# A change to a kernel

A Trainium2 kernel in raw Bass. Each change is traced through the code before it is run; then its result is given, and at the end why.

## The inputs

The reference program's inputs, by name, type and shape:

~~~text
x: float32 [3125, 256]
src: int32 [100000]
dst: int32 [100000]
edge_attr_128: float32 [100000, 128]
edge_weight: float32 [100000]
edge_weight_n2: float32 [100000]
L0_gnn_W1: float32 [256, 256]
L0_gnn_W2: float32 [256, 256]
L1_gnn_Wn: float32 [256, 256]
L1_gnn_bn: float32 [256]
L1_gnn_We: float32 [256, 128]
L1_gnn_be: float32 [256]
L1_gnn_attn: float32 [1, 1, 256]
L2_gnn_gamma: float32 [256]
L2_gnn_beta: float32 [256]
L2_gnn_W_in: float32 [256, 256]
L2_gnn_b_in: float32 [256]
L2_gnn_W_out: float32 [256, 256]
L2_gnn_b_out: float32 [256]
L2_gnn_W_x2i: float32 [512, 512]
L2_gnn_b_x2i: float32 [512]
L2_gnn_W_h2h: float32 [256, 512]
L3_gnn_W_conv: float32 [256, 128]
L3_gnn_b_conv: float32 [128]
L3_gnn_W_lin: float32 [128, 64]
L3_gnn_b_lin: float32 [64]
L3_gnn_W_dec1: float32 [64, 128]
L3_gnn_b_dec1: float32 [128]
L3_gnn_W_dec2: float32 [128, 256]
L3_gnn_b_dec2: float32 [256]
~~~

## The kernel

This version passes the check below. Parts that the changes do not touch are left out, as marked.

~~~python
import concourse.bass as bass
from concourse import mybir
from contextlib import ExitStack
fp32 = mybir.dt.float32
bf16 = mybir.dt.bfloat16
i32 = mybir.dt.int32
fp32r = mybir.dt.float32r
ALU = mybir.AluOpType
ACT = mybir.ActivationFunctionType
AX = mybir.AxisListType
ds = bass.ds
N = 3125
# ... lines 13 to 15 left out
P = 125
NB = N // P
EC = E // P
L = 128
BUCKETS = NB * NB
HALF = NB // 5
G = 2 * HALF
RING = 4
PARTS = 5
W = G // PARTS
S = 128
NU = E // L + NB * HALF + 2 * NB
NG = -(-NU // 2)
NT = NG // RING + 1
NGA = (NT + 2) * RING
NUA = 2 * NGA
FILL, FILLS = 33, 8
NCA = HALF * (FILL * (-(-(NUA - FILL * FILLS) // FILL)) + FILL * FILLS)
NCW = -(-HALF * NUA // L) * L
F = 8
SRC, DST, WIN, WOUT, EDGE, PAIRS = range(6)
# ... lines 37 to 42 left out
UNROLL = 8
# ... lines 44 to 50 left out
class Steps:
    def __init__(self, sems, unroll, amount=1, i0=0, head=0):
        self.sems, self.unroll, self.amount, self.i0, self.head = sems, unroll, amount, i0, head
    def begin(self, eng):
        if self.i0 == 0:
            for sem in self.sems:
                eng.sem_inc(sem, self.head)
    def begin_with_dma(self, pool, k):
        if self.i0 == 0:
            for sem in self.sems:
                pool.dma_start(k["spare"][k["spare_rows"]:k["spare_rows"] + 1, :], k["ones"][0:1, :]).then_inc(sem, self.head)
                k["spare_rows"] += 1
    def from_turn(self, i0):
        return Steps(self.sems, self.unroll, self.amount, i0, self.head)
# ... lines 65 to 69 left out
    def after(self, eng, i, j):
        eng.wait_ge(self.sem(j), (self._count(i, j) + 1) * self.amount + self.head)
    def freed(self, eng, i, j):
        eng.wait_ge(self.sem(j), self._count(i, j) * self.amount + self.head)
class Chain:
    def __init__(self, eng, sem, start=0):
        self.eng, self.sem, self.start, self.n = eng, sem, start, 0
# ... lines 77 to 80 left out
class Scope:
# ... lines 82 to 92 left out
    def registers(self, eng, name):
        if (eng, name) not in self.regs:
            self.regs[eng, name] = [self.ctx.enter_context(eng.register(f"{self.tag}_{name}{n}")) for n in range(G)]
        return self.regs[eng, name]
    def steps(self, name, slots=2, unroll=5, amount=1, head=0):
        return Steps([self.sem(f"{name}{s}") for s in range(slots)], unroll, amount, head=head)
# ... lines 99 to 107 left out
def group_range(eng, k, d):
    g0 = eng.value_load(k["group_start"][0:1, ds(d, 1)], min_val=0, max_val=NG - 1)
    g1 = eng.value_load(k["group_start"][0:1, ds(d + 1, 1)], min_val=1, max_val=NG)
    return g0, g1
# ... lines 112 to 131 left out
class Ring:
    def __init__(self, s, parts):
        self.parts = parts
        self.buf = s.sb("ring", [L, RING, len(parts), G * S], bf16)
# ... lines 136 to 138 left out
    def on_sp(self, sp, k, read):
        hot = k["hot"]
        at = Offsets(sp, self.scope, "unit", k["unit_at"], NUA - 1)
        def load(j):
            for u, unit in enumerate(at.pair()):
                for n, part in enumerate(self.parts):
                    sp.dma_start(self.buf[:, j % RING, n, HALF * S * u:HALF * S * u + HALF * S],
                                 hot[part][ds(unit, 1), :, :].rearrange("o p n -> (o p) n")).then_inc(self.landed[j % RING], 16)
# ... lines 147 to 175 left out
    def slot(self, r, n, c0, c1):
        return self.buf[:, ds(r, 1), n, :].rearrange("p a (c n) -> p (a c) n", n=S)[:, c0:c1, 0:P]
C = 8
GP = E // (C * P)
def phase_count(nc, k, src, dst, w_in, w_out, we, be, attn, A, B, X):
    ctx = ExitStack()
    with ctx:
# ... lines 183 to 210 left out
        hot, counted, m5ed, summed, grouped, prefixed, mined, flipped, spread, vdone = (
            a.sem(n) for n in ("hot", "counted", "m5ed", "summed", "grouped", "prefixed", "mined", "flipped", "spread", "vdone"))
# ... lines 213 to 217 left out
        with nc.Block() as block:
# ... lines 219 to 268 left out
            def _(dve):
# ... lines 270 to 289 left out
                for q in range(5):
# ... lines 291 to 296 left out
                    ins.then_inc(hot, 1)
# ... lines 298 to 313 left out
                dve.wait_ge(summed, 1)
# ... lines 315 to 322 left out
                grp, first, starts = f["grp"], f["first"], f["starts"]
                chain(v.tensor_scalar(units[:, 1:2], f["length"][:, :], 0.5, 0.5, ALU.add, ALU.mult))
                chain(v.tensor_scalar(units[:, 1:2], units[:, 1:2], MAGIC, None, ALU.add))
                v.tensor_scalar(grp[:, :], units[:, 1:2], -MAGIC, None, ALU.add).then_inc(grouped, 1)
                chain(v.tensor_tensor_scan(inc[:, :], one25[:, :], most[:, :], 0.0, ALU.mult, ALU.add))
                chain(v.tensor_tensor(first[:, :], inc[:, :], most[:, :], ALU.subtract))
# ... lines 329 to 343 left out
                chain(v.tensor_scalar(first[:, :], first[:, :], starts[:, 1:2], None, ALU.add))
                chain(v.tensor_scalar(f["base"][:, :].rearrange("d (f j) -> d f j", f=HALF),
                                      first[:, :].unsqueeze(2).to_broadcast([NB, HALF, HALF]), float(L), -float(L * MID), ALU.mult, ALU.add))
# ... lines 347 to 367 left out
            def _(pe):
# ... lines 369 to 390 left out
                for q in range(5):
                    pe.wait_ge(hot, q + 1)
# ... lines 393 to 404 left out
                ins.then_inc(summed, 1)
                pe.wait_ge(grouped, 1)
# ... lines 407 to 411 left out
SLOT, KINDS = 4, 3
def phase_front(nc, k, edge_attr, A, X):
    ctx = ExitStack()
    with ctx:
# ... lines 416 to 433 left out
        words_in, hot = b.sb("words_in", [L, UNROLL, HALF, F]), b.sb("hot", [L, SLOT, 2, HALF * S], bf16)
        hot_of = hot[:, :, :, :].rearrange("l r t (c n) -> l r t c n", n=S)
        left_in, left_out = b.sb("left_in", [L, HALF, S]), b.sb("left_out", [L, HALF, S])
# ... lines 437 to 483 left out
        with nc.Block() as block:
            @block.sync
            def _(sp):
# ... lines 487 to 508 left out
                with sp.Fori(0, turns) as i:
                    for j in range(UNROLL):
# ... lines 511 to 514 left out
                        for t in (SRC, DST):
                            sp.dma_start(k["hot"][t][ds(u, 1)].rearrange("o p n -> (o p) n"), hot[:, j % SLOT, t, :]
# ... lines 517 to 528 left out
            def _(dve):
# ... lines 530 to 577 left out
                def turn(chain, i, first, last):
                    for u in range(4):
# ... lines 580 to 583 left out
                        if not (first and u == 0):
                            pick(chain, i - (u == 0), (u - 1) % 4)
                        if u == 1 and not first:
# ... lines 587 to 625 left out
                iou, first = f["iou"], f["first"]
                firstv, bounds = f["firstv"], f["starts"]
                chain(v.tensor_scalar(firstv[:, :], first[:, :], bounds[:, 3:4], None, ALU.add))
# ... lines 629 to 634 left out
                chain(v.tensor_tensor(ended[:, :], ended[:, :], first[:, 0:1], ALU.add))
                chain(v.tensor_scalar(begun, iou[0:NB, :], ended[:, :], None, ALU.is_ge))
                chain(v.scalar_tensor_tensor(begun, iou[0:NB, :], first[:, 0:1], begun, ALU.is_ge, ALU.subtract))
                dve.sem_inc(needed, 1)
                chain(v.tensor_tensor(starts[:, 0:NB * HALF].rearrange("d (e f) -> d e f", f=HALF),
                                      first[:, :].unsqueeze(1).to_broadcast([NB, NB, HALF]),
# ... lines 641 to 643 left out
                chain(v.memset(hot[:, :, :, :], 0.0))
# ... lines 645 to 665 left out
                for sem, head in ((outs, SLOT), (tabled, 1)):
                    dve.sem_inc(sem, head)
# ... lines 668 to 688 left out
                chain(v.tensor_scalar(ended[:, :], f["starts"][:, 3:4], first[:, 0:1], f["length"][:, :], ALU.add, ALU.add))
# ... lines 690 to 705 left out
            def _(act):
# ... lines 707 to 732 left out
                def turn(i, first):
                    for u in range(4):
                        high(i, u)
                        if not (first and u < 2):
# ... lines 737 to 739 left out
                        if not (first and u < 1):
# ... lines 741 to 752 left out
                def widen(u):
# ... lines 754 to 756 left out
                    nc.scalar.copy(left_in[:, :, :].rearrange("p c n -> p (c n)"),
                                   hot[:, ds(u % SLOT, 1), SRC, :].rearrange("p a n -> p (a n)")).then_inc(cast, 1)
# ... lines 759 to 777 left out
                for sem, head in ((stored[0], 32), (stored[1], 32), (cast, SLOT), (moved, 2), (kept, UNROLL - AHEAD)):
                    act.sem_inc(sem, head)
# ... lines 780 to 800 left out
            def _(pe):
# ... lines 802 to 837 left out
                def turn(i, first, last):
                    for u in range(4):
# ... lines 840 to 843 left out
                        if not (first and u == 0):
# ... lines 845 to 868 left out
                for sem, head in ((counted_in, SLOT), (summed_in, 1), (summed_out, 1)):
                    pe.sem_inc(sem, head)
                def step(b, n, i, u0, u1, following):
# ... lines 872 to 876 left out
                    with pe.Fori(u0, u1) as u:
                        pe.wait_ge(hots, u + 1)
                        for c in range(HALF):
                            src, dst = (hot[:, ds(u % SLOT, 1), t, c * S:c * S + w].rearrange("p a n -> p (a n)") for t, w in ((SRC, S), (DST, ONE + 1)))
# ... lines 881 to 903 left out
                for g in range(GP):
                    i, h = g // 2, g % 2
                    pool.wait_ge(placed, 2 * (g // 2) + 2 + HEAD)
                    pool.wait_ge(staged, g + 1 + HEAD)
                    if g >= 2:
                        pool.wait_ge(sent[h], 16 * C * i)
                    pool.sem_inc(progress, 1)
                    for j in range(C):
                        nc.gpsimd.indirect_dma_start(
                            slots, bass.IndirectOffsetOnAxis(index[:, C * g + j:C * g + j + 1], 0),
                            stage[:, C * g + j, :], None).then_inc(sent[h], 16)
                for h in range(2):
                    pool.wait_ge(sent[h], 16 * C * (GP // 2))
                    pool.sem_inc(progress, 1)
        clear_semaphores(nc, b)
def phase_heavy(nc, k):
    ctx = ExitStack()
    with ctx:
        s = Scope(nc, ctx, "hvy")
        degree, flag, before = (s.sb(n, [P, NB]) for n in ("degree", "flag", "before"))
        triangle, place = s.sb("triangle", [P, P]), s.sb("place", [P, NB])
        steps, chosen = s.sb("steps", [P, NB]), s.sb("chosen", [P, NB, HEAVY])
        pb, pi = s.ps("pb", [128, 512]), s.ps("pi", [128, 512])
        consts, summed, prefixed, picked, found, chain_sem = (
            s.sem(n) for n in ("consts", "summed", "prefixed", "picked", "found", "chain"))
        with nc.Block() as block:
            @block.gpsimd
            def _(pool):
                nc.gpsimd.memset(triangle[:, :], 1.0).then_inc(consts, 1)
                nc.gpsimd.iota(place[:, :], [[1, NB]], 0, NB, allow_small_or_imprecise_dtypes=True).then_inc(consts, 1)
                nc.gpsimd.iota(steps[:, :], [[L * NB, NB]], 0, 0, allow_small_or_imprecise_dtypes=True).then_inc(consts, 1)
                pool.wait_ge(consts, 3)
                nc.gpsimd.affine_select(out=triangle[:, :], in_=triangle[:, :], compare_op=ALU.is_gt, fill=0.0, base=0,
                                        pattern=[[1, P]], channel_multiplier=-1).then_inc(consts, 1)
            @block.vector
            def _(dve):
                v, chain = nc.vector, Chain(dve, chain_sem)
                chain(v.tensor_reduce(degree[:, :], k["outd"][:, :, :].rearrange("p d b -> p b d"), AX.X, ALU.add))
                chain(v.tensor_scalar(flag[:, :], degree[:, :], float(EXACT), None, ALU.is_gt))
                v.tensor_scalar(k["keep"][:, :], degree[:, :], float(EXACT), None, ALU.is_le)
                chain(v.tensor_tensor_scan(before[:, :], k["ones"][0:P, 0:NB], flag[:, :], 0.0, ALU.mult, ALU.add))
                dve.sem_inc(summed, 1)
                dve.wait_ge(prefixed, 1)
                chain(v.scalar_tensor_tensor(k["rank"][:, :], before[:, :], pb[0:P, 0:1], flag[:, :], ALU.add, ALU.mult))
                chain(v.tensor_scalar(k["rank"][:, :], k["rank"][:, :], -1.0, None, ALU.add))
                v.tensor_tensor(chosen[:, :, :], k["iota"][0:P, 0:HEAVY].unsqueeze(1).to_broadcast([P, NB, HEAVY]),
                                k["rank"][:, :].unsqueeze(2).to_broadcast([P, NB, HEAVY]), ALU.is_equal).then_inc(picked, 1)
                dve.wait_ge(found, 1)
                chain(v.tensor_scalar(k["heavy_at"][:, :], steps[0:HEAVY, :], pi[0:HEAVY, 0:1], None, ALU.add))
            @block.tensor
            def _(pe):
                pe.wait_ge(consts, 4)
                pe.wait_ge(summed, 1)
                nc.tensor.matmul(pb[0:P, 0:1], triangle[:, :], before[:, NB - 1:NB], start=True, stop=True).then_inc(prefixed, 1)
                pe.wait_ge(picked, 1)
                for b in range(NB):
                    ins = nc.tensor.matmul(pi[0:HEAVY, 0:1], chosen[:, b, :], place[:, b:b + 1], start=(b == 0), stop=(b == NB - 1))
                ins.then_inc(found, 1)
        clear_semaphores(nc, s)
def phase_logits(nc, k, logit, negated, scratch):
    ctx = ExitStack()
    with ctx:
        s = Scope(nc, ctx, "lm")
        hot, planes = s.sb("hot", [L, RING, G * S], bf16), s.sb("planes", [L, RING, G * L], bf16)
        node = s.sb("node", [L, 2, G * L], bf16)
        raised, top8, tops = s.sb("raised", [L, 2, G * P]), s.sb("top8", [L, G * P]), negated
        v3, rest, z = s.sb("v3", [P, NB, 3], bf16), s.sb("rest", [P, NB]), s.sb("z", [L, G])
        least, low, floor, ones = s.sb("least", [L, 2]), s.sb("low", [1, 4]), s.sb("floor", [L, 1]), s.sb("ones", [P, L])
        greatest, diag = s.sb("greatest", [P, NB]), scratch[:, :, 0:P]
        BLOCKS, BANKS = NCW // L, 4
        WRITES = -(-BLOCKS // BANKS)
        rows = s.sb("rows", [L, BLOCKS, L], bf16)
        iop = k["iop"]
        ps = s.ps("ps", [128, 4096])
        bank = (lambda q: ps[:, 512 * q:512 * q + 512])
        landed = [s.sem(f"landed{r}") for r in range(RING)]
        hot_landed, hot_arrived = [s.sem(f"hot_landed{r}") for r in range(RING)], s.sem("hot_arrived")
        arrived, flipped, copied, written = (s.sem(n) for n in ("arrived", "flipped", "copied", "written"))
        bounded, gathered, floored, cleared = (s.sem(n) for n in ("bounded", "gathered", "floored", "cleared"))
        split, chain_sem, sloped = s.sem("split"), s.sem("chain"), s.sem("sloped")
# ... lines 984 to 990 stand in the diff
                def load_planes(g, j):
                    sp.dma_start(planes[:, j % RING, :], k["src_rows"][ds(G * g, G), :].rearrange("c l -> (c l)").partition_broadcast(L)
                                 ).then_inc(landed[j % RING], 16)
                unit_at = Offsets(sp, s, "unit", k["unit_at"], NUA - 1)
                def load_hot(g, j):
                    unit_at.load(g)
                    for t, unit in enumerate(unit_at.pair()):
                        sp.dma_start(hot[:, j % RING, HALF * S * t:HALF * S * t + HALF * S],
                                     k["hot"][DST][ds(unit, 1), :, :].rearrange("o p n -> (o p) n")).then_inc(hot_landed[j % RING], 16)
                for b in range(BLOCKS):
                    if b % BANKS == BANKS - 1 or b == BLOCKS - 1:
                        b0 = b // BANKS * BANKS
                        sp.wait_ge(copied, b + 1)
                        sp.dma_start(k["src_rows"][b0 * L:(b + 1) * L, :].rearrange("(b c) l -> c b l", c=L), rows[:, b0:b + 1, :]
                                     ).then_inc(written, 16)
                load_hot(0, 0)
                sp.wait_ge(written, 16 * WRITES)
                for j in range(3):
                    load_planes(j, j)
                sp.wait_ge(landed[0], 16)
                sp.sem_inc(arrived, 1)
                def turn(i, last):
                    for j in range(RING):
                        g = RING * i + j
                        sp.wait_ge(expanded, g + 2)
                        sp.sem_inc(passed, 1)
                        load_planes(g + 3, j + 3)
# ... lines 1018 to 1023 stand in the diff
                        sp.wait_ge(hot_landed[j], 32 * i + 32)
                        sp.sem_inc(hot_arrived, 1)
                turns = full_turns_of(sp, k)
                with sp.Fori(0, turns) as i:
                    turn(i, False)
                turns = full_turns_of(sp, k)
                turn(turns, True)
                for j in range(1, 3):
                    sp.wait_ge(landed[j], 16 * turns + 32)
                    sp.sem_inc(arrived, 1)
            @block.vector
            def _(dve):
                v = nc.vector
                def expand(g):
                    dve.wait_ge(arrived, g + 1)
                    dve.wait_ge(looked, g + 1)
                    v.tensor_scalar(node[:, ds(g % 2, 1), :].rearrange("p a n -> p (a n)"),
                                    planes[:, ds(g % RING, 1), :].rearrange("p a n -> p (a n)"), iop[:, :], None, ALU.is_equal
                                    ).then_inc(expanded, 1)
                def total(chain, g):
                    dve.wait_ge(looked, g + 3)
                    chain(v.tensor_reduce(z[:, :], ps[:, ds((g % PZ) * 512, 3 * G)].rearrange("p (c t) -> p c t", t=3), AX.X, ALU.add))
                    dve.sem_inc(summed, 1)
                    at = logit[:, ds(G * g, G)]
                    v.scalar_tensor_tensor(at, z[:, :], floor[:, :], at, ALU.subtract, ALU.add).then_inc(ready, 1)
                def slope(t, parts):
                    chain(v.tensor_scalar(t, t, floor[0:parts, :], None, ALU.add))
                    chain(v.scalar_tensor_tensor(t, t, 0.01, t, ALU.mult, ALU.max))
# ... lines 1052 to 1062 stand in the diff
                chain(v.tensor_reduce(least[0:P, 0:1], k["hs"][:, :], AX.X, ALU.min))
                v.tensor_reduce(least[:, 1:2], k["words"][:, :, 1], AX.X, ALU.min).then_inc(bounded, 1)
                values = k["hs"][:, :]
                chain(v.tensor_copy(v3[:, :, 0], values))
                chain(v.tensor_tensor(rest[:, :], values, v3[:, :, 0], ALU.subtract))
                chain(v.tensor_copy(v3[:, :, 1], rest[:, :]))
                chain(v.tensor_tensor(rest[:, :], rest[:, :], v3[:, :, 1], ALU.subtract))
                v.tensor_copy(v3[:, :, 2], rest[:, :]).then_inc(split, 1)
                dve.wait_ge(gathered, 1)
                chain(v.tensor_reduce(low[:, 0:2], bank(7)[0:1, 0:2 * L].rearrange("p (t l) -> p t l", t=2), AX.X, ALU.min))
# ... lines 1073 to 1079 stand in the diff
                total(chain, 0)
                expand(2)
                dve.wait_ge(ready, 1)
                total(chain, 1)
                n = chain.n
                dve.sem_inc(passed, 1)
                def step(g, first):
                    chain = Chain(dve, chain_sem, n + g)
                    expand(g + 3)
                    dve.wait_ge(ready, g + 2)
                    total(chain, g + 2)
                    greater(g, first)
                    assert chain.n == 1
                with dve.Fori(0, NB) as d:
                    g0, g1 = group_range(dve, k, d)
                    dve.wait_ge(joined, d + 1)
                    dve.sem_inc(passed, 1)
# ... lines 1097 to 1103 stand in the diff
                with dve.Fori(g1, turns_of(dve, k) * RING) as g:
                    dve.wait_ge(looked, g + 4)
                    dve.sem_inc(expanded, 1)
                    dve.wait_ge(looked, g + 5)
                    dve.sem_inc(summed, 1)
                    dve.sem_inc(ready, 1)
                    dve.wait_ge(lifted, g + 4)
                    dve.sem_inc(grouped, 1)
                turns = turns_of(dve, k)
                dve.wait_ge(lifted, turns * RING + 3)
                chain = Chain(dve, sloped)
                slope(logit, L)
                dve.wait_ge(turned, 1)
                v.tensor_reduce(greatest[:, :], ps[0:P, 0:NB * L].rearrange("p (b l) -> p b l", l=L), AX.X, ALU.max).then_inc(ended, 1)
                dve.wait_ge(ended, 1)
                slope(greatest[:, :], P)
                for b in range(NB):
                    ins = v.tensor_scalar(diag[:, b, :], k["ident"][0:P, 0:P], greatest[:, b:b + 1], -1.0, ALU.mult, ALU.mult)
                ins.then_inc(ended, 1)
                dve.wait_ge(turned, 2)
                v.tensor_copy(negated, ps[:, 0:NB * L].rearrange("p (b l) -> p b l", l=L)[:, :, 0:P]).then_inc(ended, 1)
                dve.wait_ge(ended, 3)
            @block.scalar
            def _(act):
                for b in range(BLOCKS):
                    act.wait_ge(flipped, b + 1)
                    nc.scalar.copy(rows[:, b, :], bank(b % BANKS)[:, 0:L]).then_inc(copied, 1)
                act.sem_inc(lifted, 3)
                with act.Fori(0, turns_of(act, k)) as i:
                    for j in range(RING):
# ... lines 1134 to 1141 stand in the diff
            @block.gpsimd
            def _(pool):
                nc.gpsimd.memset(ones[:, :], 1.0).then_inc(cleared, 1)
            @block.tensor
            def _(pe):
                t_ = nc.tensor
                for b in range(BLOCKS):
                    if b >= BANKS:
                        pe.wait_ge(copied, b - BANKS + 1)
                    t_.transpose(bank(b % BANKS)[:, 0:L], k["words"][:, b * L:(b + 1) * L, 0], k["ident"][:, :]).then_inc(flipped, 1)
                pe.wait_ge(bounded, 1)
                for t in range(2):
                    ins = t_.transpose(bank(7)[0:1, L * t:L * t + L], least[:, t:t + 1], k["ident"][:, :])
                ins.then_inc(gathered, 1)
                pe.wait_ge(cleared, 1)
                pe.wait_ge(bounded, 2)
                t_.matmul(bank(7)[:, 256:257], ones[0:1, :], low[:, 2:3], start=True, stop=True).then_inc(gathered, 1)
                pe.wait_ge(split, 1)
                pe.wait_ge(copied, BLOCKS)
                at = Offsets(pe, s, "at", k["block_at"], HALF * (HALF - 1))
                pe.sem_inc(looked, 2)
                def look(g, j):
                    units = at.pair()
                    pe.wait_ge(expanded, g + 3)
                    pe.wait_ge(summed, g + 1)
                    for c in range(G):
                        if c == G // 2:
                            at.load(g + 1)
                        ins = t_.matmul(bank(j % PZ)[0:L, 3 * c:3 * c + 3], node[0:P, j % 2, L * c:L * c + L],
                                        v3[:, ds(units[c // HALF], HALF), :][:, c % HALF, :],
                                        start=True, stop=True)
                    ins.then_inc(looked, 1)
                at.load(0)
                with pe.Fori(0, turns_of(pe, k)) as i:
                    for j in range(RING):
                        look(RING * i + j, j)
                turns = turns_of(pe, k)
                for j in range(2):
                    look(RING * turns + j, j)
                pe.wait_ge(joined, NB + 1)
                pe.wait_ge(summed, PZ + 1)
                for b in range(NB):
                    ins = t_.transpose(ps[0:P, L * b:L * b + L], tops[:, b, :], k["ident"][:, :])
                ins.then_inc(turned, 1)
                pe.wait_ge(cleared, 1)
                pe.wait_ge(ended, 2)
                for b in range(NB):
                    ins = t_.matmul(ps[:, L * b:L * b + P], ones[:, :], diag[:, b, :], start=True, stop=True)
                ins.then_inc(turned, 1)
        clear_semaphores(nc, s)
class Count:
    def __init__(self, scope, name, head=0):
        self.sem, self.head = scope.sem(name), head
    def begin(self, eng):
        eng.sem_inc(self.sem, self.head)
    def after(self, eng, d):
        eng.wait_ge(self.sem, d + 1 + self.head)
    def freed(self, eng, d):
        eng.wait_ge(self.sem, d + 1)
def blocks_of(eng, step):
    step(0, 0, 0)
    with eng.Fori(0, (NB - 1) // 2) as i:
        step(2 * i + 1, 1, i)
        step(2 * i + 2, 0, i + 1)
def row(A, d):
    return A[:, ds(d, 1), :].rearrange("p a n -> p (a n)")
class RowNorm:
    CHAINED = 5
    def __init__(self, s):
        self.stats, self.mv = s.sb("stats", [P, 2, 6]), s.sb("mv", [P, 2, 2])
        self.ve, self.sd, self.rs = s.sb("ve", [P, 2]), s.sb("sd", [P, 2]), s.sb("rs", [P, 2])
        self.shifted, self.rooted = Count(s, "shifted"), Count(s, "rooted")
        self.passed = s.sem("passed")
    def on_dve(self, nc, dve, chain, d, h, r, y):
        v = nc.vector
        chain(v.bn_stats(self.stats[:, h, :], r))
        dve.sem_inc(self.passed, 1)
        chain(v.bn_aggr(self.mv[:, h, :], self.stats[:, h, :]))
        chain(v.tensor_scalar(self.ve[:, h:h + 1], self.mv[:, h, 1:2], EPS, None, ALU.add))
        dve.sem_inc(self.shifted.sem, 1)
# ... lines 1222 to 1297 left out
PB = NB // PIECES
# ... lines 1299 to 1352 left out
def phase_conv(nc, k, tag, H, width, chained, make_row, make_tail):
    ctx = ExitStack()
    with ctx:
# ... lines 1356 to 1376 left out
        with nc.Block() as block:
# ... lines 1378 to 1439 left out
            def _(dve):
# ... lines 1441 to 1451 left out
                def top(b):
# ... lines 1453 to 1460 left out
                top(0)
                for b in range(NB):
                    if b + 1 < NB:
                        top(b + 1)
# ... lines 1465 to 1488 left out
def phase_decode(nc, k, H, X, scratch, a, out):
    ctx = ExitStack()
    with ctx:
# ... lines 1492 to 1498 left out
        top = scratch[:, 16:16 + PB, :].rearrange("p b (h n) -> p h b n", n=H0)
# ... lines 1500 to 1523 left out
        with nc.Block() as block:
# ... lines 1525 to 1631 left out
            def _(dve):
# ... lines 1633 to 1667 left out
                for q in range(PIECES):
                    part = slice(PB * q, PB * q + PB)
                    keep = k["keep"][:, part].unsqueeze(2).to_broadcast([P, PB, H0])
                    chain(v.tensor_scalar(top[:, q % 2, :, :].bitcast(i32), H[:, part, 0:H0].bitcast(i32), TOP, None, ALU.bitwise_and))
                    chain(v.tensor_tensor(halves[:, part, 0:H0], top[:, q % 2, :, :], keep, ALU.mult))
                    chain(v.tensor_tensor(top[:, q % 2, :, :], H[:, part, 0:H0], keep, ALU.mult))
                    v.tensor_tensor(halves[:, part, H0:2 * H0], top[:, q % 2, :, :], halves[:, part, 0:H0], ALU.subtract).then_inc(split, 1)
# ... lines 1675 to 1701 left out
def phase_weighted(nc, k, tag, by_dst, H, width, weight, make, attention=None, scratch=None):
    ctx = ExitStack()
    with ctx:
# ... lines 1705 to 1711 left out
        left_ready, right_ready, used = (s.steps(n, PARTS, PARTS, head=1) for n in ("left", "right", "used"))
        half = 12 if by_dst else 16
        summed, read = (s.sem("summed"), s.sem("read")) if by_dst else (None, None)
# ... lines 1715 to 1719 left out
        if attention:
            logit, negated = attention
            far, power = s.sb("far", [L, 2, G * S], bf16), s.sb("power", [L, PARTS, W, P])
            measured, powered = s.sem("measured"), s.steps("powered", PARTS, PARTS, head=1)
# ... lines 1724 to 1730 left out
        def tiles_full(eng, g1):
            for f in range(PARTS):
                used.freed(eng, g1, f)
        def tiles_free(eng, d, n):
            if n == 2 and by_dst:
                eng.wait_ge(summed, d - 1)
# ... lines 1737 to 1739 left out
        with nc.Block() as block:
# ... lines 1741 to 1744 left out
            def _(pe):
                t_ = nc.tensor
                def multiply(d, h, after_last):
                    if by_dst:
# ... lines 1749 to 1753 left out
                        ins.then_inc(summed, 1)
# ... lines 1755 to 1765 left out
                def step(d, h, n):
                    g0, g1 = group_range(pe, k, d)
# ... lines 1768 to 1772 left out
                    with pe.Fori(g0, g1) as g:
# ... lines 1774 to 1789 left out
            def _(act):
# ... lines 1791 to 1799 left out
                def take(d):
                    act.wait_ge(summed, d + 1)
                    nc.scalar.copy(hooks["rows"](act, d), product(0)).then_inc(read, 1)
                def step(d, h, n):
                    g0, g1 = group_range(act, k, d)
# ... lines 1805 to 1807 left out
                    with act.Fori(g0 + 1, g1) as g:
                        widen(g)
                    tiles_full(act, g1)
# ... lines 1811 to 1824 left out
            def _(dve):
# ... lines 1826 to 1835 left out
                def attend(d, g):
# ... lines 1837 to 1839 left out
                    for f in range(PARTS):
                        right_ready.freed(dve, g, f)
                        for c in range(W):
                            q = W * f + c
                            ins = v.scalar_tensor_tensor(power[:, f, c, :], negated[:, ds(d, 1), :].rearrange("p a n -> p (a n)"),
                                                         logit[:, ds(G * g + q, 1)],
                                                         far[:, ds(g % 2, 1), q * S:q * S + P].rearrange("p a n -> p (a n)"),
                                                         ALU.add, ALU.min)
                        ins.then_inc(powered.sem(f), 1)
                def step(d, h, n):
                    g0, g1 = group_range(dve, k, d)
                    with dve.Fori(g0, g1) as g:
                        attend(d, g)
                    tiles_full(dve, g1)
# ... lines 1854 to 2160 left out
def phase_attention(nc, k, H, X, scratch):
    with ExitStack() as ctx:
        s = Scope(nc, ctx, "soft")
        logit = k["words"][:, :, 1]
        negated = s.sb("negated", [L, NB, P])
        phase_logits(nc, k, logit, negated[:, :, :], scratch)
        phase_attended(nc, k, H, X, scratch, (logit, negated))
# ... lines 2168 to 2320 left out
def build_program(nc, a, out):
    ctx = ExitStack()
    with ctx:
        s = Scope(nc, ctx, "all")
        def dram(name, shape):
            return nc.dram_tensor(name, shape, fp32).ap()
        X, A, B = s.sb("X", [P, NB, D]), s.sb("A", [P, NB, D + 1]), s.sb("B", [P, NB, D])
        columns = (lambda q: A[:, :, :].rearrange("p b n -> p (b n)")[:, EC * q:EC * q + EC])
        k = {
# ... lines 2330 to 2335 left out
            "hot": [nc.dram_tensor(f"hot{t}", [NUA, L, HALF * S], bf16).ap() for t in (SRC, DST)], "slots": dram("slots", [L, NCA, F]),
            "dblk_rows": nc.dram_tensor("dblk_rows", [GP, C * P], bf16).ap(),
            "sblk_rows": nc.dram_tensor("sblk_rows", [GP, C * P], bf16).ap(),
            "src_rows": nc.dram_tensor("src_rows", [NCW, L], bf16).ap(), "iop": s.sb("iop", [128, 1]),
# ... lines 2340 to 2367 left out
        with ExitStack() as sorted_edges:
# ... lines 2369 to 2373 left out
            with ExitStack() as fronts:
                f = Scope(nc, fronts, "ord")
                k["outd"] = f.sb("outd", [P, NB, NB])
                k["front"] = {"dblk": columns(0), "sblk": columns(1),
# ... lines 2378 to 2380 left out
                              "base": f.sb("base", [NB, NB]), "first": f.sb("first", [NB, HALF]), "grp": f.sb("grp", [NB, 1]),
# ... lines 2382 to 2426 left out
~~~

## The check

Each version is built for the chip and then run in the instruction-level simulator with its race detector on. The run must end, and the outputs must be finite and agree with the reference within bounds. A version can fail by a data race, a semaphore race, a deadlock, NaN or inf, wrong values, a read of memory that it has not written, or a refusal by the build. The simulator fills memory that was never written with NaN and refuses most reads of bytes that still belong to an earlier tile. The race detector takes semaphore waits and drains, with what follows from them, as order. Queue order serves between TensorE's matmuls and transposes, except in the row-tile case below; on another engine it does not order a compute instruction's write after an earlier compute instruction's read, whatever the distance. It also counts as data races, when nothing orders them, two engines on one PSUM bank and 32-partition quadrant, reads included; two matmuls from different row tiles of one tiling mode into one bank and quadrant; and two Pool instructions in which different Q7 cores both read or both write the same 16 partitions, the cores being counted from each operand's start partition. A wait on an engine's compute instruction covers its earlier compute instructions. Most reads of SBUF or PSUM bytes last written under another tensor's name are refused, padding included.

## Change 1, to the kernel above

~~~diff
--- before.py
+++ after.py
@@ -984,7 +984,7 @@
         expanded, looked, summed, ready, lifted, grouped = (
             s.sem(n) for n in ("expanded", "looked", "summed", "ready", "lifted", "grouped"))
         joined, passed, turned, ended = (s.sem(n) for n in ("joined", "passed", "turned", "ended"))
-        PZ = 4
+        PZ, LIFTS = 4, G - 2
         with nc.Block() as block:
             @block.sync
             def _(sp):
@@ -1018,6 +1018,7 @@
                         sp.wait_ge(landed[(j + 1) % RING], 16 * (i + (j + 1) // RING) + 16)
                         sp.sem_inc(arrived, 1)
                         sp.wait_ge(lifted, g + 1)
+                        sp.wait_ge(grouped, g + 1)
                         sp.sem_inc(passed, 1)
                         if not last or j < 3:
                             load_hot(g + 1, j + 1)
@@ -1052,11 +1053,18 @@
                 def greater(g, first):
                     lift = raised[:, ds(g % 2, 1), :].rearrange("p a n -> p (a n)")
                     dve.wait_ge(lifted, g + 4)
-                    dve.wait_ge(grouped, g + 2)
+                    dve.wait_ge(grouped, g + 3)
+                    w = LIFTS * P
                     if first:
-                        ins = v.tensor_copy(top8[:, :], lift)
+                        v.tensor_copy(top8[:, 0:w], lift[:, 0:w])
                     else:
-                        ins = v.tensor_tensor(top8[:, :], top8[:, :], lift, ALU.max)
+                        v.tensor_tensor(top8[:, 0:w], top8[:, 0:w], lift[:, 0:w], ALU.max)
+                    for c in range(LIFTS, G):
+                        chunk, top = hot[:, ds(g % RING, 1), c * S:c * S + P].rearrange("p a n -> p (a n)"), top8[:, c * P:(c + 1) * P]
+                        if first:
+                            ins = v.tensor_scalar(top, chunk, logit[:, ds(G * g + c, 1)], None, ALU.mult)
+                        else:
+                            ins = v.scalar_tensor_tensor(top, chunk, logit[:, ds(G * g + c, 1)], top, ALU.mult, ALU.max)
                     ins.then_inc(grouped, 1)
                 chain = Chain(dve, chain_sem)
                 chain(v.memset(least[:, :], 3.0e38))
@@ -1073,7 +1081,7 @@
                 v.tensor_tensor(low[:, 2:3], low[:, 0:1], low[:, 1:2], ALU.add).then_inc(bounded, 1)
                 dve.wait_ge(gathered, 2)
                 chain(v.tensor_copy(floor[:, :], bank(7)[:, 256:257]))
-                for sem, head in ((summed, PZ), (grouped, 2), (joined, 1), (expanded, 2)):
+                for sem, head in ((summed, PZ), (grouped, 3), (joined, 1), (expanded, 2)):
                     dve.sem_inc(sem, head)
                 expand(0)
                 expand(1)
@@ -1097,7 +1105,7 @@
                     step(g0, True)
                     with dve.Fori(g0 + 1, g1) as g:
                         step(g, False)
-                    dve.wait_ge(grouped, g1 + 2)
+                    dve.wait_ge(grouped, g1 + 3)
                     v.tensor_reduce(tops[:, ds(d, 1), :].rearrange("p a n -> p (a n)"),
                                     top8[:, :].rearrange("p (c n) -> p n c", n=P), AX.X, ALU.max).then_inc(joined, 1)
                 g0, g1 = group_range(dve, k, NB - 1)
@@ -1134,8 +1142,8 @@
                         g = RING * i + j
                         act.wait_ge(ready, g + 1)
                         act.wait_ge(hot_arrived, g + 1)
-                        act.wait_ge(grouped, g + 1)
-                        for c in range(G):
+                        act.wait_ge(grouped, g + 2)
+                        for c in range(LIFTS):
                             ins = nc.scalar.activation(raised[:, j % 2, c * P:(c + 1) * P], hot[:, j, c * S:c * S + P], ACT.Copy,
                                                        scale=logit[:, ds(G * g + c, 1)])
                         ins.then_inc(lifted, 1)
~~~

### Trace

1. The hunks, in order.
   - Hunk 1: adds `LIFTS = G - 2`. With N = 3125, P = 125: NB = 25, HALF = 5, G = 10, LIFTS = 8. `PZ` stays 4.
   - Hunk 2: SP waits on `grouped >= g + 1` before `load_hot(g + 1, j + 1)`, ring `hot`.
   - Hunk 3: `greater` waits for `grouped >= g + 3`, takes columns 0:1000 of `top8` from `raised`, and columns 1000:1250 from `hot` times `logit`.
   - Hunk 4: the head of `grouped` goes from 2 to 3.
   - Hunk 5: the wait before the closing reduce goes from g1+2 to g1+3.
   - Hunk 6: ACT waits `grouped >= g + 2` and lifts only c = 0..7.

2. Count of `grouped`. Head 3, one increment per group, so greater(h) leaves h+4.
   - DVE `grouped >= g+3` means greater(g-1). At g=0 the head meets it; at g=7, 10 needs greater(6).
   - ACT `grouped >= g+2` means greater(g-2), the last reader of `raised[:, g % 2]`. At g=0 and 1 the head serves; at g=2, 4 needs greater(0).
   - The closing wait g1+3 means greater(g1-1), the last group of d.
   - The tail loop adds one per g from g1 and reaches g+4 too.
   
   All printed users of the semaphore in this phase moved by one, so none is stale.

3. Is `hot` filled before DVE reads it? `load_hot` issues two DMAs of 16 on `hot_landed[j]`. SP waits `32 * i + 32`, the full count of both, then increments `hot_arrived` to g+1. ACT waits `hot_arrived >= g+1`, and its last activation increments `lifted` to g+4 (head 3). DVE waits `lifted >= g+4` in `greater`, so the chain from DMA through SP and ACT reaches DVE. The DMAs write columns 0:640 and 640:1280; the new reads cover 1024:1149 and 1152:1277. These bytes were written, under the name `hot`.

4. Can a DMA overwrite a slot that DVE still reads? In turn g, `load_hot(g+1, ...)` fills slot (g+1)%4, which held group g-3. `lifted >= g+1` means ACT has finished g-3; the new `grouped >= g+1` means greater(g-3) has finished.
   - g=0,1,2: the slot filled is 1,2,3, never used before; the head meets the wait.
   - g=3: slot 0, group 0; 4 needs greater(0), exactly its reader.
   - g=10: slot 3, group 7; 11 needs greater(7).
   - Last turn, j=3: no load.
   
   The increment sits on the c=9 instruction, and a wait on it covers the c=8 one. The new SP wait closes this.

5. Does the new SP wait close a cycle? SP turn g needs greater(g-3), in step(g-3).
   - That step runs `expand(g)`: `arrived >= g+1`, already given in turn g-1, and `looked >= g+1`, look(g-2).
   - `total(g-1)`: `looked >= g+2`, look(g-1), which needs `expanded >= g+2`, expand(g-1), and `summed >= g`, total(g-5).
   - `lifted >= g+1`: ACT on g-3, needing `hot_arrived >= g-2` from turn g-3, `ready >= g-2` from total(g-3), and `grouped >= g-1` from greater(g-5).
   
   None needs SP past turn g-1. Conversely, step(g) needs `arrived >= g+4`, which SP gives in turn g+2; passing turn g+1 first requires greater(g-2), long done. At the start, `grouped >= 1` waits for the head increment, made right beside that of `expanded`, which the same turn already awaits.

6. The tail. Tail g waits `looked >= g+4`, adds `expanded`, waits `looked >= g+5`, then `lifted >= g+4`, then adds `grouped`. The last SP turn, g = 4T-1, needs `grouped >= 4T`, tail or group 4T-4. That needs `looked` 4T+1, look(4T-2), fed by `expanded` 4T+1, and ACT on 4T-4, whose hot data arrived three turns before. It ends. DVE performs no `hot` read there, and its earlier greater calls were waited for by `grouped >= g1+3`.

7. Could a wait on `grouped` be met by a different increment? All increments come from DVE. Each greater waits for the preceding count; the tail's sequencer increments follow the wait g1+3. The order is total, and the SP wait merely reads it. `clear_semaphores` stands outside the block in which these waits run. No ambiguity appears.

8. Is `logit` stable when DVE reads it as a scalar? The Trainium skill, on VectorE, warns that a [P,1] operand just written by the preceding DVE instruction is read stale without a semaphore. total(g) gives ready g+1. Step g executes `dve.wait_ge(ready, g + 2)`, meaning total(g+1), before greater(g). At g=0 that is ready 2. total(g+2), right in front, writes columns 10(g+2).., disjoint from 10g+8 and 10g+9. Later, `slope(logit, L)` rewrites these columns; the final g1+3 wait has covered the reads.

9. Hazards on `top8`. The first instruction touches 0:1000, then 1000:1125 and 1125:1250: disjoint, so no order among the three is needed. In place, each element is read and written by the same instruction. The previous group's writes are covered by g+3. The reduce reads all 1250 columns after g1+3; the next d overwrites them only after `joined >= d+1`, the reduce of d-1 (head 1). `first` writes all three parts, so nothing unwritten or left over from another d survives.

10. `raised` columns 1000:1250 are no longer written. The only printed reader is `lift[:, 0:w]`, 0:1000. Nothing reads the unfilled part.

11. Values and legality. ACT's Copy gave hot × logit in fp32; `tensor_scalar` mult gives the same product, and `scalar_tensor_tensor` mult then max equals lift followed by max. A bf16 input with fp32 scalar and fp32 output is legal: the Trainium skill says VectorE computes in fp32 and converts stream elements. All operands start at partition 0, so start quadrants agree. The shapes are [128,125] on all sides. The dynamic forms `ds(g % RING, 1)` and `ds(G * g + c, 1)` already occur on DVE in `expand` and in `attend`. `chain.n == 1` still holds, since the added instructions use no chain. No memory is allocated. How many registers the added offsets take on DVE is not visible.

12. Weighing. The riskiest new access is the DVE read of `hot[:, g % 4]` against the refill from SP, closed by `sp.wait_ge(grouped, g + 1)`; landing is closed through `lifted`. The shifted heads agree with every wait. The remaining doubt is register use in the left-out builder. The forecast is a pass.

Verdict before the run: it passes the check (chance of passing: 88 in 100).

### Result

The version passed the check. It also gave the right result on a Trainium2 chip.

## Why change 1 passed

A near version failed with a data race:

~~~text
RaceCondition: Single-core race (core 0)
WRITE(lm_hot) without proper synchronization with prior op READ(lm_hot) which is DVE instruction #3874, but this WRITE is only synchronized with DVE instructions through #3867. The current op is SDMA packets on HWDGE queue of SP (qSPDynamicHW) engines 0,1,2,3,4,5,6,7,8,9,10,11,12,13,14,15 (#1388 on engine 0).
[cut]
~~~

From that version to this one:

~~~diff
--- before.py
+++ after.py
@@ -1019,4 +1019,5 @@
                         sp.sem_inc(arrived, 1)
                         sp.wait_ge(lifted, g + 1)
+                        sp.wait_ge(grouped, g + 1)
                         sp.sem_inc(passed, 1)
                         if not last or j < 3:
@@ -1053,5 +1054,5 @@
                     lift = raised[:, ds(g % 2, 1), :].rearrange("p a n -> p (a n)")
                     dve.wait_ge(lifted, g + 4)
-                    dve.wait_ge(grouped, g + 2)
+                    dve.wait_ge(grouped, g + 3)
                     w = LIFTS * P
                     if first:
@@ -1081,5 +1082,5 @@
                 dve.wait_ge(gathered, 2)
                 chain(v.tensor_copy(floor[:, :], bank(7)[:, 256:257]))
-                for sem, head in ((summed, PZ), (grouped, 2), (joined, 1), (expanded, 2)):
+                for sem, head in ((summed, PZ), (grouped, 3), (joined, 1), (expanded, 2)):
                     dve.sem_inc(sem, head)
                 expand(0)
@@ -1105,5 +1106,5 @@
                     with dve.Fori(g0 + 1, g1) as g:
                         step(g, False)
-                    dve.wait_ge(grouped, g1 + 2)
+                    dve.wait_ge(grouped, g1 + 3)
                     v.tensor_reduce(tops[:, ds(d, 1), :].rearrange("p a n -> p (a n)"),
                                     top8[:, :].rearrange("p (c n) -> p n c", n=P), AX.X, ALU.max).then_inc(joined, 1)
@@ -1142,5 +1143,5 @@
                         act.wait_ge(ready, g + 1)
                         act.wait_ge(hot_arrived, g + 1)
-                        act.wait_ge(grouped, g + 1)
+                        act.wait_ge(grouped, g + 2)
                         for c in range(LIFTS):
                             ins = nc.scalar.activation(raised[:, j % 2, c * P:(c + 1) * P], hot[:, j, c * S:c * S + P], ACT.Copy,
~~~

The fragile spot is the `hot` ring. Before the change only ACT read it on the compute side, so `sp.wait_ge(lifted, g + 1)` was enough before `load_hot(g + 1, j + 1)` refilled slot (g+1)%4, last used by group g-3.

Now DVE also reads columns 1024:1149 and 1152:1277 of that slot in `greater`, after ACT's increment of `lifted`. That increment says nothing about the DVE reads.

The added `sp.wait_ge(grouped, g + 1)` covers them. With head 3, greater(h) leaves `grouped` at h+4, so g+1 is greater(g-3), the slot's last DVE reader. At g=3 the value 4 is reached by greater(0), just before slot 0 is rewritten. The first three turns fill unused slots, and the head satisfies them. The DVE, closing and ACT waits moved by one with the head and keep their meaning.

The near version lacked that SP wait and had head 2. Its message reports a WRITE of `lm_hot` from SP's HWDGE queue, ordered with DVE only through #3867, against a READ by DVE #3874. That read is likely one of the two new `hot` reads, since the message prints no line. The deciding rule is the check's: a write needs a semaphore order after an earlier read by another engine. The pass on the chip comes from its own run.

The trace in hindsight. The forecast was right. Step 4 decided it: the SP wait reaches exactly greater(g-3), and the values at g=3 (4) and g=10 (11) recount correctly. Step 2's shifted counts and step 5's cycle check also recount. 

Step 6 takes SP's last group as 4T-1. That rests on `full_turns_of` and `turns_of`, whose bodies are left out. Step 12 left register use open; the result settles that the version builds, and that neither the added wait nor the tail deadlocks.

To carry over. When a second engine starts to read a DMA-filled ring slot, check that the refill also waits on that engine's count, and recount head and offset to see that the awaited value names the slot's last reader. If the head moves, recount every other wait on that semaphore.
